# A change to a kernel

A Trainium2 kernel in raw Bass. Each change is traced through the code before it is run; then its result is given, and at the end why.

## The inputs

From the reference program:

~~~python
kernel_name = 'mk_gnn_resnorm_d4_gnn_r8_561e7b'
~~~

The reference program's inputs, by name, type and shape:

~~~text
x: float32 [12500, 16]
src: int32 [412500]
dst: int32 [412500]
edge_attr_16: float32 [412500, 16]
edge_type_8: int32 [412500]
L0_gnn_edge_emb: float32 [8, 256]
L0_gnn_w_ih: float32 [48, 16]
L0_gnn_w_hh: float32 [48, 16]
L0_gnn_b_ih: float32 [48]
L0_gnn_b_hh: float32 [48]
L1_gnn_We: float32 [16, 256]
L1_gnn_be: float32 [256]
L1_gnn_bias: float32 [16]
L2_gnn_W1: float32 [8, 16, 16]
L2_gnn_root1: float32 [16, 16]
L2_gnn_b1: float32 [16]
L2_gnn_W2: float32 [8, 16, 16]
L2_gnn_root2: float32 [16, 16]
L2_gnn_b2: float32 [16]
L3_gnn_W1: float32 [64, 32]
L3_gnn_b1: float32 [64]
L3_gnn_W2: float32 [16, 64]
L3_gnn_b2: float32 [16]
~~~

## The kernel

This version passes the check below. Parts that the changes do not touch are left out, as marked.

~~~python
from contextlib import ExitStack, contextmanager
import concourse.bass as bass
import concourse.mybir as mybir
import numpy as np
F32, I32, BF16 = mybir.dt.float32, mybir.dt.int32, mybir.dt.bfloat16
F16, F8 = mybir.dt.float16, mybir.dt.float8e4
ALU = mybir.AluOpType
ACT = mybir.ActivationFunctionType
AX = mybir.AxisListType
P = 128
N_NODES = 12500
N_EDGES = 412500
D = 16
TYPES = 8
BLOCKS = -(-N_NODES // P)
NODE_PAD = BLOCKS * P
JUNK = NODE_PAD - 1
LAST_NODES = N_NODES - (BLOCKS - 1) * P
REAL_TILES = -(-N_EDGES // P)
LOAD_GROUPS = -(-REAL_TILES // P)
TILES = LOAD_GROUPS * P
LAST_FULL = N_EDGES // P - (LOAD_GROUPS - 1) * P
LAST_EDGES = N_EDGES % P
# ... lines 24 to 31 stand in the diff
SELF = GROUPS
NT = GROUPS + 1
BATCH = 10
BATCHES = NT // BATCH
SPREAD = 3
HOTS = GROUPS * SPREAD + 1
SLOTS = QUADS * P * NT
TRASH = SLOTS + TILES * P
RW = D + 5
ST_SEL = HOTS * P
ST_KIND = ST_SEL + NT * P
ST_CODE = ST_KIND + NT * 8
ST_SELT = ST_CODE + NT * 4
ST_BYTES = ST_SELT + NT * P
NOWHERE = 1000000.0
SHARE = 11
# ... lines 48 to 51 left out
AW = D + 1
# ... lines 53 to 56 left out
BOUNDED = "a block's range ends with the last tile, and a step or two of pads follow"
# ... lines 58 to 60 left out
    sb = lambda name, shape, dt=F32: ctx.enter_context(nc.sbuf_tensor(name, shape, dt))
# ... lines 62 to 70 left out
    m.upper_b = sb("upper_b", [P, P], BF16)
    m.ones_b = sb("ones_b", [P, P], BF16)
# ... lines 73 to 77 left out
    m.node = sb("node", [P, BLOCKS])
    m.code_of = sb("code_of", [P, SPREAD])
# ... lines 80 to 83 left out
    m.last = sb("last", [1, BLOCKS], I32)
# ... lines 85 to 104 left out
    sb = lambda name, shape, dt=F32: ctx.enter_context(nc.sbuf_tensor(name, shape, dt))
# ... lines 106 to 111 left out
def stage_semaphores(nc, prefix):
    with ExitStack() as ctx:
        used = []
        def sem(name):
            used.append(ctx.enter_context(nc.semaphore(f"{prefix}_{name}")))
# ... lines 117 to 123 left out
def load_and_constants(nc, m, e, a, tables, rec, spills):
    with ExitStack() as ctx:
        sb = lambda name, shape, dt=F32: ctx.enter_context(nc.sbuf_tensor(name, shape, dt))
        pb = lambda name, shape: ctx.enter_context(nc.psum_tensor(name, shape, F32))
        sem = ctx.enter_context(stage_semaphores(nc, "load"))
        raw = [sb(f"raw{n}", [P, LOAD_GROUPS, P], I32) for n in range(3)]
        row = [sb(f"row{n}", [P, P]) for n in range(3)]
        wih = sb("wih", [D, 3 * D])
        emb = sb("emb", [D, TYPES * D])
        ia, ib, ic = (r[:, :, :].rearrange("p j t -> p (j t)") for r in raw)
        wide_zero = sb("wide_zero", [P, NT * RW])
        tmin = sb("tmin", [P, LOAD_GROUPS])
        tmax = sb("tmax", [P, LOAD_GROUPS])
        tnum = sb("tnum", [P, LOAD_GROUPS])
        tback = sb("tback", [P, LOAD_GROUPS])
# ... lines 139 to 144 stand in the diff
        odd = sb("odd", [1, 2], I32)
        need = sb("need", [1, QUADS, Q])
        start_tile = sb("start_tile", [1, QUADS, Q])
        limit = sb("limit", [1, QUADS])
        sofar = [sb(f"sofar{n}", [1, QUADS + 1]) for n in range(2)]
        ps_w = pb("ps_w", [P, 3 * D])
        ps_t = [pb(f"ps_t{n}", [P, P]) for n in range(3)]
# ... lines 152 to 158 left out
        rows_ready, cols_in_psum, cols_taken, w0_in_psum, ends_ready, ends_in_psum, span_ready, span_in_psum = (
            sem(n) for n in ("rows_ready", "cols_in_psum", "cols_taken", "w0_in_psum", "ends_ready", "ends_in_psum",
# ... lines 161 to 163 left out
        with nc.Block() as block:
            @block.sync
            def _(sp):
                ids = (a["src"], a["dst"], a["edge_type_8"])
                full = (LOAD_GROUPS - 1) * P * P
                for n in range(3):
                    sp.dma_start(raw[n][:, 0:LOAD_GROUPS - 1, :],
                                 ids[n][0:full].rearrange("(j t e) -> t j e", t=P, e=P)).then_inc(ids_in, 16)
# ... lines 172 to 197 left out
            def small_loads():
# ... lines 199 to 227 left out
                for p in range(3):
                    for side in range(2):
                        at = (3 * side + p) * (D + 1)
                        for n in range(2):
                            part = (n + side) % 2
                            yield m.w3s[at:at + D, n * HID:(n + 1) * HID], a["w3_1_t"][part * D:(part + 1) * D, :]
            n_w[0] = len(list(small_loads()))
            @block.scalar
            def _(act):
                act.wait_ge(zeros_made, 5)
                for out, in_ in small_loads():
# ... lines 239 to 247 stand in the diff
            @block.gpsimd
            def _(pool):
# ... lines 250 to 294 left out
            def _(dve):
                v = nc.vector
                count = [0]
                def link(ins):
                    count[0] += 1
                    ins.then_inc(dve_step, 1)
                    dve.wait_ge(dve_step, count[0])
# ... lines 302 to 346 left out
                link(v.tensor_scalar(span_i[:, 2:3], span[:, 3:4], float(C - 1), float(C), ALU.add, ALU.max))
                link(v.tensor_scalar(span_i[:, 2:3], span_i[:, 2:3], C.bit_length() - 1, None, ALU.arith_shift_right))
# ... lines 349 to 351 left out
                dve.wait_ge(span_in_psum, 1)
                v.tensor_copy(start_tile[:, :, :].rearrange("a n q -> a (n q)")[:, 0:BLOCKS], ps_s[0:1, 1, 0:BLOCKS])
                link(v.tensor_copy(need[:, :, :].rearrange("a n q -> a (n q)")[:, 0:BLOCKS], ps_s[0:1, 2, 0:BLOCKS]))
                v.memset(sofar[0][:, 0:1], 0.0)
                link(v.tensor_reduce(sofar[0][:, 1:QUADS + 1], need[:, :, :], AX.X, ALU.max))
                link(v.tensor_scalar(limit[:, :], sofar[0][:, 1:QUADS + 1], -float(C), float(TILES), ALU.mult, ALU.add))
                v.tensor_tensor(m.quad_tile0[:, :, :], start_tile[:, :, :],
                                limit[:, :].unsqueeze(2).to_broadcast([1, QUADS, Q]), ALU.min)
                for n in range(5):
                    d, old, new = 1 << n, sofar[n & 1], sofar[1 - (n & 1)]
                    v.tensor_copy(new[:, 0:d], old[:, 0:d])
                    link(v.tensor_tensor(new[:, d:QUADS + 1], old[:, d:QUADS + 1], old[:, 0:QUADS + 1 - d], ALU.add))
                link(v.tensor_copy(m.quad_steps[0:1, 0:QUADS + 1], sofar[1][:, :]))
                link(v.tensor_scalar(odd[:, 1:2], m.quad_steps[0:1, QUADS:QUADS + 1], RING, None, ALU.add))
                v.tensor_scalar(m.quad_steps[0:1, QUADS + 1:QUADS + 2], odd[:, 1:2], -RING, None, ALU.bitwise_and)
# ... lines 367 to 369 left out
                link(v.tensor_scalar(odd[:, 0:1], total, 1, None, ALU.bitwise_and))
                link(v.tensor_tensor(total, total, odd[:, 0:1], ALU.add))
                v.tensor_scalar(m.last[0:1, :], m.steps[0:1, 1:BLOCKS + 1], 1.0, None, ALU.subtract)
# ... lines 373 to 403 stand in the diff
                v.memset(m.ones_b[:, :], 1.0)
def sort_pass(nc, m, e, attr, rec, stream, tail):
    with ExitStack() as ctx:
        sb = lambda n, shape, dt=F32: ctx.enter_context(nc.sbuf_tensor(f"sort_{n}", shape, dt))
        pb = lambda n, shape: ctx.enter_context(nc.psum_tensor(f"sort_{n}", shape, F32))
        sem = ctx.enter_context(stage_semaphores(nc, "sort"))
        ring = sb("ring", [P, RING, Q, C, RW])
# ... lines 411 to 452 stand in the diff
            return i0, i1
        def first_tiles(eng, n):
            return [eng.value_load(m.quad_tile0[0:1, bass.ds(n, 1), q:q + 1].squeeze(1), min_val=0, max_val=REAL_TILES - 1)
                    for q in range(Q)]
        def all_steps(eng):
            i0 = eng.value_load(m.quad_steps[0:1, QUADS:QUADS + 1], min_val=1, max_val=1 << 20)
            i1 = eng.value_load(m.quad_steps[0:1, QUADS + 1:QUADS + 2], min_val=RING, max_val=1 << 20)
            return i0, i1
        def tiles(at, n):
            return bass.ds(nc.s_assert_within(at, 0, TILES - n, skip_runtime_bounds_check_because=BOUNDED), n)
        def local(i, i0):
            return nc.s_assert_within(i - i0, 0, TILES // C, skip_runtime_bounds_check_because=BOUNDED) & LOCAL
        def place_of(i):
            return bass.ds(i & (RING - 1), 1)
        def hots(h):
            return made[:, h, :].bitcast(F8)
        with nc.Block() as block:
            @block.sync
            def _(sp):
                rows = attr.rearrange("(t p) f -> p t f", p=P)
                def load_attrs(n):
# ... lines 474 to 485 stand in the diff
                    sp.sem_inc(sp_passed, 1)
                    sp.wait_ge(built, b + 1)
                    sp.sem_inc(sp_passed, 1)
# ... lines 489 to 491 left out
                def store(b, h):
                    sp.wait_ge(built, b + 1 + 2)
                    sp.sem_inc(sp_passed, 1)
                    sp.wait_ge(stored, b * 32 + 64)
                    sp.sem_inc(sp_passed, 1)
                    sp.dma_start(stream[bass.ds(b, 1), :, :].squeeze(0), made[:, h, 0:ST_CODE // 2]).then_inc(stored, 16)
                    sp.dma_start(tail[bass.ds(b, 1), :, :].squeeze(0), made[:, h, ST_CODE // 2:]).then_inc(stored, 16)
                def move_blocks(n, blocks):
                    _, i1 = quad_range(sp, n)
                    sp.wait_ge(scattered, i1 + RING)
                    sp.sem_inc(sp_passed, 1)
                    load_records(n * Q, n, 0)
                    load_records(n * Q + 1, n, 1)
                    for q in range(blocks):
                        store(n * Q + q, q & 1)
# ... lines 507 to 512 stand in the diff
                    move_blocks(n, Q)
                move_blocks(QUADS - 1, BLOCKS - (QUADS - 1) * Q)
                sp.wait_ge(spill_made, 1)
                for q in range(Q):
                    n = sp.value_load(m.spill[0:1, Q + 1 + q:Q + 2 + q], min_val=0, max_val=TILES * P)
                    at = nc.s_assert_within(n + SLOTS, 0, TRASH, skip_runtime_bounds_check_because=BOUNDED)
                    sp.dma_start(rec[q][bass.ds(at, P), :], zero_rec[:, :]).then_inc(wiped, 16)
                sp.wait_ge(wiped, 16 * Q)
                sp.wait_ge(stored, (BLOCKS + 2) * 32)
            @block.gpsimd
            def _(pool):
# ... lines 524 to 530 stand in the diff
                        for c in range(C):
                            for q in range(Q):
                                pool.wait_ge(landed[q], u * (16 * C) + (s * C + c) * 16)
                                pool.sem_inc(passed, 1)
                                nc.gpsimd.indirect_dma_start(
                                    out=rec[q], out_offset=bass.IndirectOffsetOnAxis(ap=idx[:, s, q, c:c + 1], axis=0),
                                    in_=ring[:, s, q, c, :], in_offset=None).then_inc(landed[q], 16)
                            if c == 0:
                                pool.sem_inc(scattered, 1)
                for q in range(Q):
                    pool.wait_ge(landed[q], end * (16 * C))
                pool.sem_inc(scattered, 1)
# ... lines 543 to 551 stand in the diff
                        place = place_of(i)
                        act.wait_ge(scattered, i + 1)
                        for q in range(Q):
                            now = tiles(t0[q] + local(i, i0) * C, C)
                            last = nc.scalar.activation(keys[:, place, q, :].squeeze(1), e.key[:, now], ACT.Identity,
                                                        bias=key_bias[:, bass.ds(n, 1), q:q + 1].squeeze(1))
# ... lines 558 to 577 stand in the diff
                def count(a):
# ... lines 579 to 598 stand in the diff
                    count(i0 + n)
                    with pe.Fori(i0, i1) as i:
                        count(i + n + 1)
                        count_late(i)
                def turn(b, h):
                    pe.wait_ge(codes_made, b + 1)
                    for n in range(NT // 2):
                        pe.wait_ge(rows_taken, b * (NT // 2) + n + 1)
# ... lines 607 to 610 left out
                        last.then_inc(rows_ready, 1)
                one_quad(0)
                with pe.Fori(0, QUADS - 1) as n:
                    one_quad(n + 1)
                    for q in range(Q):
                        turn(n * Q + q, q & 1)
                for b in range((QUADS - 1) * Q, BLOCKS):
                    turn(b, b & 1)
# ... lines 619 to 624 stand in the diff
                v.tensor_copy(none[:, :], m.trash_row[:, :].to_broadcast([P, Q * C])).then_inc(ring_made, 1)
                v.tensor_scalar(row_first[:, :], m.first[:, 0:QUADS], float(NT), None, ALU.mult).then_inc(ring_made, 1)
                for q in range(Q):
                    v.tensor_scalar(key_bias[:, :, q], m.minus_first[:, 0:QUADS], 3.0 * NT, -float(q * P * NT), ALU.mult, ALU.add)\
                        .then_inc(ring_made, 1)
                dve.wait_ge(ring_made, 5 + Q)
# ... lines 631 to 646 stand in the diff
                    my_keys = keys[:, place_of(i), :, :].squeeze(1)
                    done = [0]
                    def made_one(ins):
                        done[0] += 1
                        ins.then_inc(step, 1)
                        return done[0]
# ... lines 653 to 666 stand in the diff
                    n_rank = made_one(v.tensor_reduce(rank[:, :, :], before[:, :, :, :], AX.X, ALU.add))
                    need(n_inside)
                    n_here = made_one(v.scalar_tensor_tensor(here[:, :, :], off[:, :, :], float(NT), inside[:, :, :],
                                                             ALU.is_lt, ALU.mult))
                    need(n_rank)
                    v.tensor_scalar(late[:, :, :], rank[:, :, :], float(P), None, ALU.is_ge).then_inc(late_made, 1)
                    n_slot = made_one(v.scalar_tensor_tensor(slot[:, :, :], rank[:, :, :], float(NT), my_keys, ALU.mult, ALU.add))
# ... lines 674 to 686 left out
                    dve.wait_ge(scattered, i + 1)
# ... lines 688 to 690 left out
                def one_quad(n):
                    i0, i1 = quad_range(dve, n)
# ... lines 693 to 696 left out
                    dve.wait_ge(base_made, n + 1)
# ... lines 698 to 701 left out
                    dve.sem_inc(taken, 1)
                def build(b, h):
                    now = hots(h)
# ... lines 705 to 708 left out
                    v.tensor_scalar(dst_lo[:, h, :], recb[:, h, :, D + 2:D + 3].squeeze(2), m.minus_first[:, bass.ds(b, 1)],
                                    None, ALU.add).then_inc(step_b, 1)
                    dve.wait_ge(stored, b * 32 + 32)
                    dve.sem_inc(dve_passed, 1)
                    v.tensor_copy(made[:, h, ST_CODE // 2:ST_SELT // 2].bitcast(F32), recb[:, h, :, D + 1:D + 2].squeeze(2))
                    v.tensor_tensor(now[:, ST_KIND:ST_CODE].rearrange("p (j t) -> p j t", t=TYPES),
                                    m.iota[:, 1:1 + TYPES].unsqueeze(1).to_broadcast([P, NT, TYPES]),
                                    recb[:, h, :, D + 3:D + 4].to_broadcast([P, NT, TYPES]), ALU.is_equal, saturate=False)
                    dve.wait_ge(step_b, b + 1)
                    dve.sem_inc(dve_passed, 1)
                    for q in range(BATCHES):
                        js = slice(q * BATCH, (q + 1) * BATCH)
                        v.tensor_tensor(now[:, ST_SEL + q * BATCH * P:ST_SEL + (q + 1) * BATCH * P]
                                        .rearrange("p (j n) -> p j n", n=P),
# ... lines 723 to 746 stand in the diff
                    one_quad(n + 1)
                    for q in range(Q):
                        build(n * Q + q, q & 1)
                i0, i1 = all_steps(dve)
                with dve.Fori(i0, i1) as i:
                    dve.wait_ge(scattered, i + 1)
                    v.tensor_copy(idx[:, place_of(i), :, :].squeeze(1).rearrange("p q c -> p (q c)"), none[:, :])\
# ... lines 754 to 756 left out
                v.tensor_scalar(spill_f[:, :], late_base[0:1, :], float(P - 1 - SLOTS), float(P), ALU.add, ALU.max)\
                    .then_inc(base_made, 1)
                v.tensor_scalar(m.spill[:, Q + 1:2 * Q + 1], late_base[0:1, :], float(SLOTS), None, ALU.subtract)\
                    .then_inc(spill_made, 1)
                dve.wait_ge(base_made, QUADS + 1)
                v.tensor_copy(spill_i[:, :], spill_f[:, :]).then_inc(base_made, 1)
                dve.wait_ge(base_made, QUADS + 2)
                v.tensor_scalar(spill_i[:, :], spill_i[:, :], 7, None, ALU.logical_shift_right).then_inc(base_made, 1)
                dve.wait_ge(base_made, QUADS + 3)
                v.tensor_copy(spill_sum[0][:, :], spill_i[:, :]).then_inc(base_made, 1)
                dve.wait_ge(base_made, QUADS + 4)
                v.tensor_copy(spill_sum[1][:, 0:1], spill_sum[0][:, 0:1])
                v.tensor_tensor(spill_sum[1][:, 1:Q], spill_sum[0][:, 1:Q], spill_sum[0][:, 0:Q - 1], ALU.add).then_inc(base_made, 1)
                dve.wait_ge(base_made, QUADS + 5)
                v.tensor_copy(spill_sum[0][:, 0:2], spill_sum[1][:, 0:2])
                v.tensor_tensor(spill_sum[0][:, 2:Q], spill_sum[1][:, 2:Q], spill_sum[1][:, 0:Q - 2], ALU.add).then_inc(base_made, 1)
                dve.wait_ge(base_made, QUADS + 6)
                v.tensor_copy(m.spill[:, 1:Q + 1], spill_sum[0][:, :])
def spill_pass(nc, m, name, rec, table, sums, wide, by_attr):
    cols = wide * D + (0 if by_attr else TYPES)
    with ExitStack() as ctx:
        sb = lambda n, shape, dt=F32: ctx.enter_context(nc.sbuf_tensor(f"{name}_{n}", shape, dt))
        pb = lambda n, shape: ctx.enter_context(nc.psum_tensor(f"{name}_{n}", shape, F32))
# ... lines 780 to 787 left out
        place = sb("place", [P, 1])
# ... lines 789 to 792 left out
        src_ready, turned, same_made, outer_made, sums_ready, place_made, out_ready, step, passed = (
# ... lines 794 to 800 left out
        with nc.Block() as block:
            @block.sync
            def _(sp):
                n = count(sp)
                for q in range(Q):
                    with sp.Fori(n[q], n[q + 1]) as i:
                        sp.wait_ge(out_ready, i + 1)
                        sp.sem_inc(passed, 1)
                        at = nc.s_assert_within((i - n[q]) * P + SLOTS, 0, TRASH, skip_runtime_bounds_check_because=BOUNDED)
# ... lines 810 to 875 left out
def kind_pass(nc, m, name, stream, spilled, share, by_count=None, count=False, weights=(), width=D):
# ... lines 877 to 879 left out
    with ExitStack() as ctx:
        sb = lambda n, shape, dt=F32: ctx.enter_context(nc.sbuf_tensor(f"{name}_{n}", shape, dt))
        pb = lambda n, shape: ctx.enter_context(nc.psum_tensor(f"{name}_{n}", shape, F32))
# ... lines 883 to 885 left out
        full = [sb(f"full{n}", [P, BATCH, cols_all], BF16) for n in range(2)]
# ... lines 887 to 906 left out
        with nc.Block() as block:
# ... lines 908 to 928 left out
            def _(pool):
                g = nc.gpsimd
                with nc.Fori(0, BLOCKS, 2, engines=[pool.engine], hint_back_edge=True) as pair:
                    b = nc.s_assert_within(pair, 0, BLOCKS - 2, skip_runtime_bounds_check_because=EVEN)
                    for h in range(2):
                        now = bass.ds((b + h) * SHARE + share * SHARE * BLOCKS, SHARE)
# ... lines 935 to 944 left out
            def _(pe):
                mm = nc.tensor.matmul
                def gather(b, q, h):
                    now = hots(h)
# ... lines 949 to 951 left out
                    for n in range(BATCH):
                        j = q * BATCH + n
                        spread = SPREAD if j < GROUPS else 1
                        for k in range(spread):
                            at = j * SPREAD + k
                            rows = m.own48[:, (5 * j >> 1) + k, :, :] if j < GROUPS else own_rows[:, h, :, :]
                            last = mm(got[q & 1][:, n * 3 * D:(n + 1) * 3 * D], now[:, at * P:(at + 1) * P],
                                      rows, start=k == 0, stop=k == spread - 1)
                    last.then_inc(gathered, 1)
                def scatter(b, q, h):
                    now = hots(h)
# ... lines 963 to 1076 left out
        sb = lambda n, shape, dt=F32: ctx.enter_context(nc.sbuf_tensor(f"{name}_{n}", shape, dt))
        pb = lambda n, shape: ctx.enter_context(nc.psum_tensor(f"{name}_{n}", shape, F32))
# ... lines 1079 to 1259 left out
        sb = lambda n, shape, dt=F32: ctx.enter_context(nc.sbuf_tensor(f"{name}_{n}", shape, dt))
        sem = ctx.enter_context(stage_semaphores(nc, name))
        tmp = [sb(f"tmp{n}", [P, BLOCKS, D]) for n in range(4)]
        one = [sb(f"one{n}", [P, BLOCKS]) for n in range(2)]
# ... lines 1264 to 1271 left out
                def link(ins):
                    count[0] += 1
                    ins.then_inc(step, 1)
                    dve.wait_ge(step, count[0])
# ... lines 1276 to 1303 left out
def relu_pass(nc, m, table_out):
    h_ready, h_out = m.dma_sem("h_ready"), m.dma_sem("h_out")
    with nc.sbuf_tensor("h_keep", [P, BLOCKS, D], F32) as keep, nc.Block() as block:
# ... lines 1307 to 1348 left out
        sb = lambda n, shape, dt=F32: ctx.enter_context(nc.sbuf_tensor(f"x4_{n}", shape, dt))
        pb = lambda n, shape: ctx.enter_context(nc.psum_tensor(f"x4_{n}", shape, F32))
# ... lines 1351 to 1370 left out
        place = sb("place", [P, 2])
# ... lines 1372 to 1376 left out
        rows = pb("rows", [P, 4, P])
# ... lines 1378 to 1383 left out
        LINKS = 17
# ... lines 1385 to 1458 left out
                    def link(ins):
                        done[0] += 1
                        ins.then_inc(step, 1)
                        dve.wait_ge(step, i * LINKS + done[0])
# ... lines 1463 to 1501 left out
def slot_sheaf_pass(nc, m, stream, tail):
# ... lines 1503 to 1505 left out
    SUB = 4
    NS = NT // SUB
    with ExitStack() as ctx:
        sb = lambda n, shape, dt=F32: ctx.enter_context(nc.sbuf_tensor(f"sheaf_{n}", shape, dt))
        pb = lambda n, shape: ctx.enter_context(nc.psum_tensor(f"sheaf_{n}", shape, F32))
# ... lines 1511 to 1553 left out
        LINKS = 10
# ... lines 1555 to 1561 left out
        with nc.Block() as block:
# ... lines 1563 to 1654 left out
            def _(pe):
# ... lines 1656 to 1718 left out
                def all_sums(start):
                    for n, bank in enumerate(by_src + [acc_bank]):
                        for c in range(2):
                            last = mm(bank[:, c * 256:(c + 1) * 256], m.zeros[:, 0:P], m.zeros[:, 0:256], start=start, stop=not start,
                                      skip_group_check=True)
# ... lines 1724 to 1757 left out
            def _(dve):
                v = nc.vector
                made = [0]
                def link(ins):
                    made[0] += 1
                    ins.then_inc(parts_made, 1)
                    dve.wait_ge(parts_made, made[0])
# ... lines 1765 to 1787 left out
                for p in range(3):
                    at = p * (D + 1)
# ... lines 1790 to 1810 left out
                def compute(n, k):
# ... lines 1812 to 1818 left out
                    flat = lambda t: t.rearrange("p k n d -> p k (n d)")
# ... lines 1820 to 1847 left out
                def transposed_hots(n, q, h, k):
                    dve.wait_ge(summed, n + 1)
                    code = st[h][:, ST_CODE // 2:ST_SELT // 2].bitcast(F32)
# ... lines 1851 to 1939 left out
def gnn_kernel(nc, a, out):
# ... lines 1941 to 1947 left out
    spills = [dram(f"spill{n}", (NODE_PAD + P, AW * D if n == 1 else TYPES * D + TYPES)) for n in range(4)]
    with ExitStack() as ctx:
        m = memory(nc, ctx)
# ... lines 1951 to 1960 stand in the diff
        split_pass(nc, m, "s0", first=True)
        spill_pass(nc, m, "x0", rec, tables[0], spills[0], TYPES, False)
        kind_pass(nc, m, "e0", stream, spills[0], 0, count=True, weights=(m.w0a[:, :], m.w0x[:, :]), width=4 * D)
# ... lines 1964 to 2003 left out
~~~

## The check

Each version is built for the chip and then run in the instruction-level simulator with its race detector on. The run must end, and the outputs must be finite and agree with the reference within bounds. A version can fail by a data race, a semaphore race, a deadlock, NaN or inf, wrong values, a read of memory that it has not written, or a refusal by the build. The simulator fills memory that was never written with NaN and refuses most reads of bytes that still belong to an earlier tile.

## Change 1, to the kernel above

~~~diff
--- before.py
+++ after.py
@@ -24,8 +24,8 @@
 G = 4
 Q = 4
 QUADS = -(-BLOCKS // Q)
-C = 2
-RING = 16
+C = 4
+RING = 8
 ATTR_TILES = TILES
 GROUP = 320
 GROUPS = N_NODES // GROUP
@@ -139,6 +139,7 @@
         has = sb("has", [P, BLOCKS, LOAD_GROUPS])
         has2 = sb("has2", [P, BLOCKS, LOAD_GROUPS])
         fa = sb("fa", [P, TILES])
+        src_i = sb("src_i", [P, TILES], I32)
         ends = sb("ends", [P, 2, BLOCKS])
         span = sb("span", [BLOCKS, 8])
         span_i = sb("span_i", [BLOCKS, 4], I32)
@@ -239,9 +240,11 @@
                     act.dma_start(out, in_).then_inc(w_in, 16)
                 def group(j):
                     act.wait_ge(cols_in_psum, j + 1)
-                    nc.scalar.copy(e.src_i[:, bass.ds(j * P, P)], ps_t[0][:, :])
-                    nc.scalar.copy(e.dst_f[:, bass.ds(j * P, P)], ps_t[1][:, :])
-                    nc.scalar.activation(e.kind[:, bass.ds(j * P, P)], ps_t[2][:, :], ACT.Copy, bias=1.0).then_inc(cols_taken, 1)
+                    field = lambda n: e.fields[:, bass.ds(j * P, P), n:n + 1].squeeze(2)
+                    nc.scalar.copy(src_i[:, bass.ds(j * P, P)], ps_t[0][:, :])
+                    nc.scalar.copy(field(3), ps_t[0][:, :])
+                    nc.scalar.copy(field(1), ps_t[1][:, :])
+                    nc.scalar.activation(field(2), ps_t[2][:, :], ACT.Copy, bias=1.0).then_inc(cols_taken, 1)
                 with act.Fori(0, LOAD_GROUPS) as j:
                     group(j)
                 act.wait_ge(w_in, 16 * n_w[0])
@@ -373,31 +376,31 @@
                 v.tensor_scalar(m.steps[0:1, BLOCKS + 1:BLOCKS + 2], total, 2.0, None, ALU.subtract)
                 v.tensor_scalar(m.steps[0:1, BLOCKS + 2:BLOCKS + 3], total, 4.0, None, ALU.subtract)
                 dve.wait_ge(cols_taken, LOAD_GROUPS)
-                link(v.tensor_scalar(ia, e.src_i[:, :], P - 1, None, ALU.bitwise_and))
+                link(v.tensor_scalar(ia, src_i[:, :], P - 1, None, ALU.bitwise_and))
                 link(v.tensor_copy(m.src_lo[:, :], ia))
-                link(v.tensor_scalar(ib, e.src_i[:, :], 7, None, ALU.logical_shift_right))
+                link(v.tensor_scalar(ib, src_i[:, :], 7, None, ALU.logical_shift_right))
                 link(v.tensor_copy(m.src_hi[:, :], ib))
-                link(v.tensor_scalar(ib, e.src_i[:, :], 6, None, ALU.logical_shift_right))
+                link(v.tensor_scalar(ib, src_i[:, :], 6, None, ALU.logical_shift_right))
                 link(v.tensor_scalar(ib, ib, 205, None, ALU.mult))
                 link(v.tensor_scalar(ib, ib, 10, None, ALU.logical_shift_right))
                 link(v.tensor_scalar(ib, ib, GROUPS - 1, None, ALU.min))
                 link(v.tensor_scalar(ic, ib, 5, None, ALU.mult))
                 link(v.tensor_scalar(ic, ic, 1, None, ALU.logical_shift_right))
                 link(v.tensor_scalar(ic, ic, P, None, ALU.mult))
-                link(v.tensor_tensor(ic, e.src_i[:, :], ic, ALU.subtract))
-                link(v.tensor_tensor(e.key[:, :], e.src_i[:, :], e.dst_f[:, :], ALU.is_equal))
+                link(v.tensor_tensor(ic, src_i[:, :], ic, ALU.subtract))
+                link(v.tensor_tensor(e.key[:, :], src_i[:, :], e.fields[:, :, 1], ALU.is_equal))
                 link(v.tensor_tensor(ia, ia, ic, ALU.subtract))
                 link(v.tensor_scalar(fa[:, :], ib, -1.0, float(SELF), ALU.mult, ALU.add))
                 link(v.tensor_tensor(ia, ia, e.key[:, :], ALU.mult))
                 link(v.tensor_tensor(ic, ic, ia, ALU.add))
-                link(v.tensor_scalar(e.code[:, :], ic, 1.0, None, ALU.add))
+                link(v.tensor_scalar(e.fields[:, :, 0], ic, 1.0, None, ALU.add))
                 link(v.tensor_tensor(fa[:, :], fa[:, :], e.key[:, :], ALU.mult))
                 link(v.tensor_tensor(fa[:, :], fa[:, :], ib, ALU.add))
-                link(v.tensor_copy(ia, e.dst_f[:, :]))
+                link(v.tensor_copy(ia, e.fields[:, :, 1]))
                 link(v.tensor_scalar(ia, ia, 7, None, ALU.logical_shift_right))
                 link(v.tensor_scalar(e.key[:, :], ia, float(P * NT), None, ALU.mult))
                 link(v.tensor_tensor(e.key[:, :], e.key[:, :], fa[:, :], ALU.add))
-                link(v.tensor_scalar(fa[:, :], e.dst_f[:, :], float(N_NODES), NOWHERE, ALU.is_ge, ALU.mult))
+                link(v.tensor_scalar(fa[:, :], e.fields[:, :, 1], float(N_NODES), NOWHERE, ALU.is_ge, ALU.mult))
                 link(v.tensor_tensor(e.key[:, :], e.key[:, :], fa[:, :], ALU.add))
                 link(v.tensor_copy(m.ident_h[:, :], m.ident[:, :]))
                 link(v.tensor_copy(m.upper_b[:, :], m.upper[:, :]))
@@ -411,42 +414,45 @@
         idx = sb("idx", [P, RING, Q, C], I32)
         keys = sb("keys", [P, RING, Q, C])
         key_bias = sb("key_bias", [P, QUADS, Q])
-        attrs = sb("attrs", [P, 4, Q, C, D])
-        hot = sb("hot", [P, 2, Q, C, NT], BF16)
+        hot_all = sb("hot", [P, 2, 2, Q // 2 * (C + 1) * NT], BF16)
+        hots_of = hot_all[:, :, :, 0:Q // 2 * C * NT].rearrange("p a w (q c g) -> p a w q c g", q=Q // 2, c=C)
         row_first = sb("row_first", [P, QUADS])
         row = sb("row", [P, NT])
         base = sb("base", [P, Q, NT])
         before = sb("before", [P, Q, C, NT])
         rank, off, inside, here, slot, part, over = (
             sb(n, [P, Q, C]) for n in ("rank", "off", "inside", "here", "slot", "part", "over"))
-        late = sb("late", [P, Q, C], BF16)
+        late_wide = sb("late", [P, Q * (C + 1)], BF16)
+        late = late_wide[:, 0:Q * C].rearrange("p (q c) -> p q c", q=Q)
         late_base = sb("late_base", [P, Q])
         none = sb("none", [P, Q * C], I32)
         recb = sb("recb", [P, 2, NT, RW])
         code = sb("code", [P, 2, 2, NT], F16)
+        rows_sb = sb("rows_sb", [P, 2, NT, P], F16)
         dst_lo = sb("dst_lo", [P, 2, NT])
         made = sb("made", [P, 2, ST_BYTES // 2], BF16)
         spill_f = sb("spill_f", [1, Q])
         spill_i = sb("spill_i", [1, Q], I32)
         spill_sum = [sb(f"spill_sum{k}", [1, Q]) for k in range(2)]
         zero_rec = sb("zero_rec", [P, RW])
-        ps_count = pb("ps_count", [P, 2, 512])
-        ps_before = ps_count[:, :, 0:Q * C * NT].rearrange("p a (q c g) -> p a q c g", q=Q, c=C)
-        ps_total = ps_count[:, :, Q * C * NT:Q * C * NT + Q * NT].rearrange("p a (q g) -> p a q g", q=Q)
+        HALF = Q // 2
+        ps_count = pb("ps_count", [P, 2, 2, 512])
+        ps_before = ps_count[:, :, :, 0:HALF * C * NT].rearrange("p a w (q c g) -> p a w q c g", q=HALF, c=C)
+        ps_total = ps_count[:, :, :, HALF * C * NT:HALF * C * NT + HALF * NT].rearrange("p a w (q g) -> p a w q g", q=HALF)
         ps_late_all = pb("ps_late", [P, 512])
         ps_late = ps_late_all[:, 0:Q * C].rearrange("p (q c) -> p q c", q=Q)
         ps_late_total = ps_late_all[:, Q * C:Q * C + Q]
         ps_rows = pb("ps_rows", [P, 2, 4, P])
         (keys_ready, fields_ready, idx_ready, scattered, hot_made, counted, taken, late_made, late_counted, step,
          rows_ready, rows_taken, codes_made, built, passed, sp_passed, base_made, ring_made, spill_made, step_b,
-         dve_passed) = (
+         dve_passed, rows_used) = (
             sem(n) for n in (
                 "keys_ready", "fields_ready", "idx_ready", "scattered", "hot_made", "counted", "taken", "late_made",
                 "late_counted", "step", "rows_ready", "rows_taken", "codes_made", "built", "passed", "sp_passed",
-                "base_made", "ring_made", "spill_made", "step_b", "dve_passed"))
+                "base_made", "ring_made", "spill_made", "step_b", "dve_passed", "rows_used"))
         landed = [m.dma_sem(f"sort_landed{q}") for q in range(Q)]
         attr_in, rec_in, stored, wiped = (m.dma_sem(f"sort_{n}") for n in ("attr_in", "rec_in", "stored", "wiped"))
-        LINKS = 11
+        LINKS = 12
         def quad_range(eng, n):
             i0 = eng.value_load(m.quad_steps[0:1, bass.ds(n, 1)], min_val=0, max_val=1 << 20)
             i1 = eng.value_load(m.quad_steps[0:1, bass.ds(n + 1, 1)], min_val=1, max_val=1 << 20)
@@ -474,12 +480,10 @@
                     i0, i1 = quad_range(sp, n)
                     t0 = first_tiles(sp, n)
                     with sp.Fori(i0, i1) as i:
-                        sp.wait_ge(attr_in, i * (16 * Q))
-                        sp.sem_inc(sp_passed, 1)
-                        sp.wait_ge(fields_ready, i + 1)
+                        sp.wait_ge(scattered, i + 1)
                         sp.sem_inc(sp_passed, 1)
                         for q in range(Q):
-                            sp.dma_start(attrs[:, bass.ds(i & 3, 1), q, :, :].squeeze(1),
+                            sp.dma_start(ring[:, place_of(i), q, :, 0:D].squeeze(1),
                                          rows[:, tiles(t0[q] + local(i, i0) * C, C), :]).then_inc(attr_in, 16)
                 def load_records(b, n, q):
                     sp.wait_ge(rec_in, b * 16)
@@ -507,6 +511,7 @@
                         if q + 2 < blocks:
                             load_records(n * Q + q + 2, n, q + 2)
                 sp.sem_inc(stored, 64)
+                sp.wait_ge(ring_made, 5 + Q)
                 load_attrs(0)
                 with sp.Fori(0, QUADS - 1) as n:
                     load_attrs(n + 1)
@@ -524,7 +529,9 @@
                 _, end = all_steps(pool)
                 with pool.Fori(0, end, RING) as u:
                     for s in range(RING):
-                        pool.wait_ge(fields_ready, u + s + 5)
+                        pool.wait_ge(fields_ready, u + s + 1)
+                        pool.sem_inc(passed, 1)
+                        pool.wait_ge(attr_in, u * (16 * Q) + (s + 1) * (16 * Q))
                         pool.sem_inc(passed, 1)
                         pool.wait_ge(idx_ready, u + s + 1)
                         pool.sem_inc(passed, 1)
@@ -543,9 +550,8 @@
             @block.scalar
             def _(act):
                 act.sem_inc(scattered, RING - 1)
-                act.sem_inc(fields_ready, 4)
                 act.wait_ge(ring_made, 5 + Q)
-                with act.Fori(0, QUADS) as n:
+                def prepare(n):
                     i0, i1 = quad_range(act, n)
                     t0 = first_tiles(act, n)
                     with act.Fori(i0, i1) as i:
@@ -558,20 +564,30 @@
                         last.then_inc(keys_ready, 1)
                         for q in range(Q):
                             now = tiles(t0[q] + local(i, i0) * C, C)
-                            at = lambda f: ring[:, place, q, :, f:f + 1].squeeze(1).squeeze(2)
-                            nc.scalar.copy(at(D + 1), e.code[:, now])
-                            nc.scalar.copy(at(D + 2), e.dst_f[:, now])
-                            nc.scalar.copy(at(D + 3), e.kind[:, now])
-                            nc.scalar.copy(at(D + 4), e.src_i[:, now])
-                        act.wait_ge(attr_in, i * (16 * Q) + 16 * Q)
-                        nc.scalar.copy(ring[:, place, :, :, 0:D].squeeze(1), attrs[:, bass.ds(i & 3, 1), :, :, :].squeeze(1))\
-                            .then_inc(fields_ready, 1)
-                i0, i1 = all_steps(act)
-                with act.Fori(i0, i1) as i:
-                    act.wait_ge(scattered, i + 1)
-                    nc.scalar.copy(keys[:, place_of(i), :, :].squeeze(1).rearrange("p q c -> p (q c)"), none[:, :])\
-                        .then_inc(keys_ready, 1)
-                    nc.scalar.copy(ring[:, place_of(i), 0, :, 0:1].squeeze(1).squeeze(2), e.code[:, 0:C]).then_inc(fields_ready, 1)
+                            last = nc.scalar.copy(ring[:, place, q, :, D + 1:D + 5].squeeze(1), e.fields[:, now, :])
+                        last.then_inc(fields_ready, 1)
+                def pads():
+                    i0, i1 = all_steps(act)
+                    with act.Fori(i0, i1) as i:
+                        act.wait_ge(scattered, i + 1)
+                        nc.scalar.copy(keys[:, place_of(i), :, :].squeeze(1).rearrange("p q c -> p (q c)"), none[:, :])\
+                            .then_inc(keys_ready, 1)
+                        nc.scalar.copy(ring[:, place_of(i), 0, :, D + 1:D + 5].squeeze(1), e.fields[:, 0:C, :]).then_inc(fields_ready, 1)
+                def take_rows(b):
+                    for n in range(NT // 2):
+                        what, at = n // (NT // 4), 4 * (n % (NT // 4))
+                        act.wait_ge(rows_ready, b * (NT // 2) + n + 1)
+                        if n % (NT // 4) == 0:
+                            act.wait_ge(rows_used, b * 2 + what + 1)
+                        nc.scalar.copy(rows_sb[:, what, at:at + 4, :], ps_rows[:, n & 1, :, :]).then_inc(rows_taken, 1)
+                prepare(0)
+                with act.Fori(0, QUADS - 1) as n:
+                    prepare(n + 1)
+                    for q in range(Q):
+                        take_rows(n * Q + q)
+                pads()
+                for b in range((QUADS - 1) * Q, BLOCKS):
+                    take_rows(b)
             @block.tensor
             def _(pe):
                 mm = nc.tensor.matmul
@@ -579,20 +595,24 @@
                     now = bass.ds(a & 1, 1)
                     pe.wait_ge(hot_made, a + 1)
                     pe.wait_ge(taken, a + 1)
-                    one = lambda c: hot[:, now, :, c, :].squeeze(1)
-                    mm(ps_before[:, now, :, :, :].squeeze(1), m.upper_b[:, :], hot[:, now, :, :, :].squeeze(1),
-                       start=True, stop=False, skip_group_check=True)
-                    mm(ps_before[:, now, :, 1, :].squeeze(1), m.ones_b[:, :], one(0), start=False, stop=True,
-                       skip_group_check=True)
-                    for c in range(C):
-                        last = mm(ps_total[:, now, :, :].squeeze(1), m.ones_b[:, :], one(c), start=c == 0, stop=c == C - 1)
+                    for w in range(2):
+                        one = lambda c: hots_of[:, now, w, :, c, :].squeeze(1)
+                        mm(ps_count[:, now, w, 0:HALF * C * NT + HALF * NT].squeeze(1), m.upper_b[:, :],
+                           hot_all[:, now, w, :].squeeze(1), start=True, stop=False, skip_group_check=True)
+                        for c in range(C):
+                            for later in range(c + 1, C):
+                                mm(ps_before[:, now, w, :, later, :].squeeze(1), m.ones_b[:, :], one(c), start=False, stop=True,
+                                   skip_group_check=True)
+                            last = mm(ps_total[:, now, w, :, :].squeeze(1), m.ones_b[:, :], one(c), start=False, stop=c == C - 1,
+                                      skip_group_check=True)
                     last.then_inc(counted, 1)
                 def count_late(i):
                     pe.wait_ge(late_made, i + 1)
-                    mm(ps_late, m.upper_b[:, :], late[:, :, :], start=True, stop=False, skip_group_check=True)
-                    mm(ps_late[:, :, 1], m.ones_b[:, :], late[:, :, 0], start=False, stop=True, skip_group_check=True)
+                    mm(ps_late_all[:, 0:Q * (C + 1)], m.upper_b[:, :], late_wide[:, :], start=True, stop=False, skip_group_check=True)
                     for c in range(C):
-                        last = mm(ps_late_total, m.ones_b[:, :], late[:, :, c], start=c == 0, stop=c == C - 1)
+                        for later in range(c + 1, C):
+                            mm(ps_late[:, :, later], m.ones_b[:, :], late[:, :, c], start=False, stop=True, skip_group_check=True)
+                        last = mm(ps_late_total, m.ones_b[:, :], late[:, :, c], start=False, stop=c == C - 1, skip_group_check=True)
                     last.then_inc(late_counted, 1)
                 def one_quad(n):
                     i0, i1 = quad_range(pe, n)
@@ -619,6 +639,8 @@
             @block.vector
             def _(dve):
                 v = nc.vector
+                v.memset(hot_all[:, :, :, :], 0.0)
+                v.memset(late_wide[:, :], 0.0)
                 v.memset(ring[:, :, :, :, :], 1.0).then_inc(ring_made, 1)
                 v.memset(late_base[:, :], float(SLOTS)).then_inc(ring_made, 1)
                 v.memset(zero_rec[:, :], 0.0).then_inc(ring_made, 1)
@@ -631,16 +653,18 @@
                 dve.sem_inc(counted, 2)
                 dve.sem_inc(taken, 2)
                 dve.sem_inc(rows_taken, 2)
+                dve.sem_inc(rows_used, 2)
                 dve.sem_inc(built, 2)
                 def find(i, n):
                     a = i + n
                     now = bass.ds(a & 1, 1)
                     dve.wait_ge(counted, a + 1)
                     dve.wait_ge(keys_ready, i + 1)
-                    v.tensor_tensor(hot[:, now, :, :, :].squeeze(1).rearrange("p q c g -> p (q c) g"),
-                                    keys[:, place_of(i), :, :].squeeze(1).rearrange("p q c -> p (q c)")
-                                    .unsqueeze(2).to_broadcast([P, Q * C, NT]),
-                                    row[:, :].unsqueeze(1).to_broadcast([P, Q * C, NT]), ALU.is_equal).then_inc(hot_made, 1)
+                    shape = [P, 2, HALF * C, NT]
+                    v.tensor_tensor(hot_all[:, now, :, 0:HALF * C * NT].squeeze(1).rearrange("p w (k g) -> p w k g", g=NT),
+                                    keys[:, place_of(i), :, :].squeeze(1).rearrange("p (w q) c -> p w (q c)", w=2)
+                                    .unsqueeze(3).to_broadcast(shape),
+                                    row[:, :].unsqueeze(1).unsqueeze(1).to_broadcast(shape), ALU.is_equal).then_inc(hot_made, 1)
                 def place(i, n):
                     a = i + n
                     now = bass.ds(a & 1, 1)
@@ -653,14 +677,18 @@
                     def need(number):
                         dve.wait_ge(step, i * LINKS + number)
                     dve.wait_ge(counted, a + 3)
-                    n_before = made_one(v.tensor_tensor(
-                        before[:, :, :, :], ps_before[:, now, :, :, :].squeeze(1),
-                        base[:, :, :].unsqueeze(2).to_broadcast([P, Q, C, NT]), ALU.add))
+                    halves = lambda x: x.rearrange("p (w q) c g -> p w q c g", w=2)
+                    for w in range(2):
+                        n_before = made_one(v.tensor_tensor(
+                            halves(before[:, :, :, :])[:, w, :, :, :], ps_before[:, now, w, :, :, :].squeeze(1),
+                            base[:, w * HALF:(w + 1) * HALF, :].unsqueeze(2).to_broadcast([P, HALF, C, NT]), ALU.add))
                     n_off = made_one(v.tensor_scalar(off[:, :, :], my_keys, row[:, 0:1], None, ALU.subtract))
                     need(n_before)
-                    v.tensor_tensor(base[:, :, :], base[:, :, :], ps_total[:, now, :, :].squeeze(1), ALU.add).then_inc(taken, 1)
-                    n_mine = made_one(v.tensor_tensor(before[:, :, :, :], before[:, :, :, :], hot[:, now, :, :, :].squeeze(1),
-                                                      ALU.mult))
+                    v.tensor_tensor(base[:, :, :].rearrange("p (w q) g -> p w q g", w=2),
+                                    base[:, :, :].rearrange("p (w q) g -> p w q g", w=2),
+                                    ps_total[:, now, :, :, :].squeeze(1), ALU.add).then_inc(taken, 1)
+                    flat = before[:, :, :, :].rearrange("p (w q) c g -> p w (q c g)", w=2)
+                    n_mine = made_one(v.tensor_tensor(flat, flat, hot_all[:, now, :, 0:HALF * C * NT].squeeze(1), ALU.mult))
                     need(n_off)
                     n_inside = made_one(v.tensor_scalar(inside[:, :, :], off[:, :, :], 0.0, None, ALU.is_ge))
                     need(n_mine)
@@ -723,24 +751,21 @@
                                         m.iota[:, :].unsqueeze(1).to_broadcast([P, BATCH, P]),
                                         dst_lo[:, h, js].unsqueeze(2).to_broadcast([P, BATCH, P]), ALU.is_equal, saturate=False)
                     hot3 = now[:, 0:GROUPS * SPREAD * P].rearrange("p (j k n) -> p j k n", k=SPREAD, n=P)
-                    for n in range(NT // 4):
-                        dve.wait_ge(rows_ready, b * (NT // 2) + n + 1)
+                    for w in range(2):
+                        j0, j1 = w * NT // 2, min((w + 1) * NT // 2, GROUPS)
+                        dve.wait_ge(rows_taken, b * (NT // 2) + (w + 1) * (NT // 8) + 2)
                         dve.sem_inc(dve_passed, 1)
-                        full = min(4, GROUPS - 4 * n)
                         for k in range(SPREAD):
-                            last = v.tensor_scalar(hot3[:, 4 * n:4 * n + full, k, :], ps_rows[:, n & 1, 0:full, :],
-                                                   m.code_of[:, k:k + 1], None, ALU.is_equal, saturate=False)
-                        if full < 4:
-                            last = v.tensor_scalar(now[:, (HOTS - 1) * P:HOTS * P], ps_rows[:, n & 1, full, :],
-                                                   m.code_of[:, 0:1], None, ALU.is_equal, saturate=False)
-                        last.then_inc(rows_taken, 1)
-                    for n in range(NT // 4, NT // 2):
-                        dve.wait_ge(rows_ready, b * (NT // 2) + n + 1)
-                        dve.sem_inc(dve_passed, 1)
-                        at = ST_SELT + (n - NT // 4) * 4 * P
-                        v.tensor_scalar(now[:, at:at + 4 * P], ps_rows[:, n & 1, :, :].rearrange("p k n -> p (k n)"),
-                                        m.node[:, 0:1], None, ALU.is_equal, saturate=False).then_inc(rows_taken, 1)
+                            last = v.tensor_scalar(hot3[:, j0:j1, k, :], rows_sb[:, 0, j0:j1, :], m.code_of[:, k:k + 1], None,
+                                                   ALU.is_equal, saturate=False)
+                    last = v.tensor_scalar(now[:, (HOTS - 1) * P:HOTS * P], rows_sb[:, 0, SELF, :], m.code_of[:, 0:1], None,
+                                           ALU.is_equal, saturate=False)
+                    last.then_inc(rows_used, 1)
                     dve.wait_ge(rows_taken, b * (NT // 2) + NT // 2 + 2)
+                    dve.sem_inc(dve_passed, 1)
+                    v.tensor_scalar(now[:, ST_SELT:ST_SELT + NT * P], rows_sb[:, 1, :, :].rearrange("p j n -> p (j n)"),
+                                    m.node[:, 0:1], None, ALU.is_equal, saturate=False).then_inc(rows_used, 1)
+                    dve.wait_ge(rows_used, b * 2 + 4)
                     dve.sem_inc(built, 1)
                 one_quad(0)
                 with dve.Fori(0, QUADS - 1) as n:
@@ -1951,10 +1976,7 @@
         with ExitStack() as edges:
             e = type("EdgeKeys", (), {})()
             e.key = edges.enter_context(nc.sbuf_tensor("key", [P, TILES], F32))
-            e.code = edges.enter_context(nc.sbuf_tensor("code", [P, TILES], F16))
-            e.kind = edges.enter_context(nc.sbuf_tensor("kind", [P, TILES], BF16))
-            e.src_i = edges.enter_context(nc.sbuf_tensor("src_i", [P, TILES], I32))
-            e.dst_f = edges.enter_context(nc.sbuf_tensor("dst_f", [P, TILES], F32))
+            e.fields = edges.enter_context(nc.sbuf_tensor("fields", [P, TILES, 4], F32))
             load_and_constants(nc, m, e, a, tables, rec, spills + sums)
             sort_pass(nc, m, e, a["attr"], rec, stream, tail)
         memory_after_sort(nc, ctx, m)
~~~

### Trace

1. Hunks in order.
- Constants: C 2→4, RING 16→8.
- Load stage: new `src_i`; ACT fills `src_i` and `e.fields` columns 0..3; the DVE chain is renamed to them.
- Sort buffers: `attrs` gone; `hot_all`, `late_wide`, `rows_sb` and the four-bank `ps_count` come in; new semaphore `rows_used`; LINKS 12.
- SP: `load_attrs` writes `ring` directly and waits on `scattered`, with an added `ring_made` wait.
- Pool: `fields_ready` offset changes; new wait on `attr_in`.
- ACT: `prepare`, `pads`, `take_rows`.
- PE: `count`, `count_late`.
- DVE: memsets, seeds, `find`, `place`, `build`.
- Kernel body: `e.code`, `e.kind`, `e.src_i`, `e.dst_f` become `e.fields`.

2. Numbers. BLOCKS = 98, QUADS = 25, GROUPS = 39, NT = 40, REAL_TILES = 3223, LOAD_GROUPS = 26, TILES = 3328. PSUM in the sort: `ps_count` is 4 banks, `ps_late` 1, `ps_rows` 2, so 7 of 8. The ring is 8*4*4*21*4 = 10752 bytes, equal to the old 16*4*2*21*4. `rows_sb` adds 20480 bytes and edge storage grows from 53248 to 66560. The persistent buffers are partly left out, so no SBUF total can be formed.

3. Load stage. Are the four columns written before they are read? ACT writes 1, 2, 3 and `src_i`, with `cols_taken` on the last; DVE has `dve.wait_ge(cols_taken, LOAD_GROUPS)`. Column 0 comes from the linked `e.fields[:, :, 0]` write. The ring takes D+1..D+4 = code, dst, kind, src, the old order. Closed.

4. `count`. HALF*C*NT + HALF*NT = 320 + 80 = 400 columns, inside a 512-word bank, and the last dimension of `hot_all` is 2*5*40 = 400. The start matmul covers all 400 and clears the bank's bits. The tail of `hot_all` is zero from the memset and `find` writes only 0:320, so the totals start at 0 and accumulate over c = 0..3. `later` gives each c the sum of the earlier ones. `count_late` does the same over 20 columns. Closed.

5. `place`. `n_before` is now two instructions, so 11 becomes 12 = LINKS. `need(n_before)` uses the second number, which covers the first. The `find` shape [128, 2, 8, 40] matches its output [128, 2, 320] split by 40. Closed.

6. `rows_sb`. Can ACT overwrite rows still being compared? ACT for b and `what` waits for `rows_used` at b*2+what+1. With the seed of 2 and two increments per block, 2b+1 is reached after block b-1's code compare and 2b+2 after its SELT compare. DVE reads j 0..19 after `rows_taken` 20b+7, five copies, and j 20..39 after 20b+12, ten copies. The final wait 2b+4 is seed 2 + 2(b+1). PE's first `rows_taken` wait can be met only by the seed, since ACT increments only after PE has made rows. Both banks are freed by ACT's own copies. F16 holds code values up to a few hundred exactly. Closed.

7. Ring slot reuse. Does SP overwrite attributes still being scattered? SP at step i waits for `scattered` i+1 with seed 7, so i-6 real increments. Increment k follows the c == 0 waits of step k-1, which require all `landed` counts through step k-2. Thus step i-8 has landed. Closed for the overwrite.

8. Now the completion side of the same DMAs. The removed line was `sp.wait_ge(attr_in, i * (16 * Q))`, which kept one step's four DMAs in flight. The new loop has only `sp.wait_ge(scattered, i + 1)`. With seed 7, steps i = 0..6 pass at once: 7*4 = 28 DMAs, each adding 16 to the one `attr_in`.

Pool at u = 0, s = 0 waits for `attr_in` 0 + 64. Must those 64 be step 0's? Step 0 issues four DMAs of 16, step 1 four more, with no wait between. The Trainium skill's DMA page states that completion is not FIFO per issuing engine, and that with in-flight DMAs sharing a semaphore a later DMA's early engine completions can fill the count. For example, 60 increments from step 0 and 4 from step 1 give 64 while part of `ring[:, 0, q, :, 0:D]` is not written.

Does another wait cover it? `fields_ready` counts ACT's columns D+1..D+4 and `idx_ready` counts DVE's indices; neither orders the attribute DMA. The indirect DMA then reads `ring[:, s, q, c, :]`, all 21 columns. The wait does not identify the increments it needs. Finding: a semaphore race at the first steps, with an unordered read behind it.

9. A middle step. At i = 100, Pool waits for 101*64 = 6464. SP may be several steps ahead, up to the slot reuse limit, so the ambiguity persists. The other DMA streams stay separated: `landed[q]` is waited on before each scatter, `rec_in` at b*16 before each load, `stored` at b*32+64 before each store.

10. Last steps. Pool runs to `end` = (total + 8) & -8, at least one pad beyond total. ACT's `pads` increments `keys_ready` and `fields_ready`, and SP issues attributes only for the 25 quads, so `attr_in` ends at 64*total. Pool at pad step total waits for 64*(total+1). Could a pad supply it? ACT's pads do not, SP's printed lines after `load_attrs` do not, and DVE's pad tail at lines 754 to 756 is left out though unchanged, from a version whose only `attr_in` waits concerned real steps. Pool would stop there. SP in `move_blocks(24, 2)` would wait for `scattered` total+8 while it stands at 7+total. Second finding: a hang at the end of the sort.

11. Remaining places. The ring memset is ordered before SP's first DMA by `sp.wait_ge(ring_made, 5 + Q)`, and before ACT's writes by its own wait; the counts 5+Q are unchanged. DMA columns 0:D and ACT columns D+1..D+4 are disjoint bytes, and column D keeps its 1.0. The two `hot_all` and `late_wide` memsets precede the signalled ring memset on DVE. Nothing further.

12. Weighing. Two faults stand. The hang needs the whole sort to run to its first pad. The shared `attr_in` count is met at Pool's step 0 with up to 28 DMAs outstanding, and it concerns the ordering, not a lucky schedule, so a race detector meets it first. If the detector were to treat one queue's increments as ordered, a hang would be what remains. The forecast is a semaphore race on `attr_in`, with the deadlock next.

Verdict before the run: it fails with a semaphore race (chance of passing: 3 in 100).

### Result

The version failed with a semaphore race.

~~~text
SemaphoreRace: Pool (I-1019) waits for semaphore $146 sort_attr_in >= 64, which can be met by SP (I-524) (incremented it to 16), SP (I-537) (incremented it to 32), SP (I-550) (incremented it to 48), SP (I-563) (incremented it to 64) and also by SP (I-563) (incremented it to 64), SP (I-524) (incremented it to 80), SP (I-537) (incremented it to 96), SP (I-550) (incremented it to 112): on hardware the wait may pass after either.
~~~

## Trying a fix

Step 8 found it: Pool's `sort_attr_in >= 64` (step 0's four DMAs) can count SP's I-524, I-537, I-550, I-563 of two iterations. SP must wait between steps. Step 10's missing pad counts also need supply; separately, `take_rows` withholds the next quad's key from DVE's extra `find`.

~~~diff
--- before.py
+++ after.py
@@ -481,4 +481,6 @@
                     t0 = first_tiles(sp, n)
                     with sp.Fori(i0, i1) as i:
+                        sp.wait_ge(attr_in, i * (16 * Q))
+                        sp.sem_inc(sp_passed, 1)
                         sp.wait_ge(scattered, i + 1)
                         sp.sem_inc(sp_passed, 1)
@@ -517,4 +519,8 @@
                     load_attrs(n + 1)
                     move_blocks(n, Q)
+                i0, i1 = all_steps(sp)
+                with sp.Fori(i0, i1) as i:
+                    sp.wait_ge(attr_in, i * (16 * Q))
+                    sp.sem_inc(attr_in, 16 * Q)
                 move_blocks(QUADS - 1, BLOCKS - (QUADS - 1) * Q)
                 sp.wait_ge(spill_made, 1)
@@ -555,4 +561,5 @@
                     i0, i1 = quad_range(act, n)
                     t0 = first_tiles(act, n)
+                    act.wait_ge(hot_made, i0 + n)
                     with act.Fori(i0, i1) as i:
                         place = place_of(i)
@@ -567,10 +574,11 @@
                             last = nc.scalar.copy(ring[:, place, q, :, D + 1:D + 5].squeeze(1), e.fields[:, now, :])
                         last.then_inc(fields_ready, 1)
+                    act.wait_ge(scattered, i1 + 1)
+                    nc.scalar.copy(keys[:, place_of(i1), :, :].squeeze(1).rearrange("p q c -> p (q c)"), none[:, :])\
+                        .then_inc(keys_ready, 1)
                 def pads():
                     i0, i1 = all_steps(act)
                     with act.Fori(i0, i1) as i:
                         act.wait_ge(scattered, i + 1)
-                        nc.scalar.copy(keys[:, place_of(i), :, :].squeeze(1).rearrange("p q c -> p (q c)"), none[:, :])\
-                            .then_inc(keys_ready, 1)
                         nc.scalar.copy(ring[:, place_of(i), 0, :, D + 1:D + 5].squeeze(1), e.fields[:, 0:C, :]).then_inc(fields_ready, 1)
                 def take_rows(b):
@@ -660,5 +668,5 @@
                     now = bass.ds(a & 1, 1)
                     dve.wait_ge(counted, a + 1)
-                    dve.wait_ge(keys_ready, i + 1)
+                    dve.wait_ge(keys_ready, a + 1)
                     shape = [P, 2, HALF * C, NT]
                     v.tensor_tensor(hot_all[:, now, :, 0:HALF * C * NT].squeeze(1).rearrange("p w (k g) -> p w k g", g=NT),
~~~

Each attribute step starts after all earlier increments, so Pool's count is unambiguous; SP supplies 64 per pad. PE's printed counts show one extra `find` per quad. A dummy key now serves it before `take_rows`, and `hot_made` orders its overwrite. The extra find likely uses slot i1, in left-out lines. That assumption, the shifted key count and left-out pad lines are the main risks; the direct ring loads and ordering by `scattered` stay. Chance of passing: 76 in 100.

The patched version passed the check.

The pass confirms that the patched SP wait removes the race; it was not run on a chip. Attribute DMAs of successive steps no longer overlap; one semaphore per ring slot would be another way to mend that. The pad supply and the key changes were not tested alone, so neither is proven. That `take_rows` withholds a key from DVE's extra `find` rests partly on left-out lines 698 to 701; it is likely, though the text before the patch states it flatly.

## Why change 1 failed

The message says that two sets of increments can meet Pool's wait for 64. The Trainium skill's DMA page gives the reason: completion is not FIFO per issuing engine, and in-flight DMAs sharing a semaphore can fill each other's count. Before the change, `sp.wait_ge(attr_in, i * (16 * Q))` let a step issue its DMAs only after all increments of the earlier steps, so ACT's wait had one meaning. That page reports stale partitions on trn2 from this pattern, so on a chip Pool could scatter attributes that had not landed (this kernel was not run there).

The trace in hindsight. The forecast was right. Step 8 decided it: the seed of 7, 7*4 = 28 outstanding DMAs, the wait for 64, and the check that `fields_ready` and `idx_ready` cover other data. One phrase of step 1 is false: ACT does not fill column 0 of `e.fields`, only columns 1, 2 and 3. Column 0 comes from the DVE write to `e.fields[:, :, 0]`, as step 3 says. The verdict does not rest on it.

The result settles step 12's doubt whether the detector treats one queue's increments as ordered: for these DMAs it does not. Step 10's hang was not run, and it partly rested on lines 754 to 756, which are left out. The patched version supplies the pads' counts from SP before the last `move_blocks`, so its pass does not show what would happen without them.

The trace does not examine whether `take_rows`, which now stands between two quads' keys on ACT, closes a cycle with DVE and PE. The patched version guards against that, but no run showed such a hang.

To carry over. When a wait on a load's own DMA semaphore goes with the removed lines, count how many of its DMAs can then be in flight under the waits that remain. A consumer's threshold on that one semaphore needs every increment of later steps ordered after that wait, or after the increments that the wait counts, and every step the consumer runs, pads included, needs its increments.
